# Rescheduling of the last node block's work, the y split and the output epilogue around the second adjacency pass

A Trainium2 kernel in raw Bass, reviewed for correctness before it was run.

## The reference

~~~python
import numpy as np
import jax
import jax.numpy as jnp
def _softmax(x, axis=-1):
    return jax.nn.softmax(x, axis=axis)
def _gelu(x):
    return jax.nn.gelu(x, approximate=True)
def _silu(x):
    return jax.nn.silu(x)
def _sigmoid(x):
    return jax.nn.sigmoid(x)
def _layernorm(x, axis=-1, eps=1e-05):
    m = jnp.mean(x, axis=axis, keepdims=True)
    v = jnp.var(x, axis=axis, keepdims=True)
    return (x - m) / jnp.sqrt(v + eps)
def _scatter_add(tgt, idx, src, axis=0):
    return tgt.at[idx].add(src)
def _segment_sum(src, seg, n):
    return jax.ops.segment_sum(src, seg, n)
kernel_name = 'mk_adj_preln_d2_adj_r2_fa40a3'
def setup_inputs(seed: int=0):
    np.random.seed(seed)
    _w = jnp.asarray
    def _rec_inputs():
        import jax
        import jax.numpy as jnp
        _gk = jax.random.key(seed)
        x = -0.0005207 + 1.001 * jax.random.normal(jax.random.fold_in(_gk, 1), (4096, 128), jnp.float32)
        _a = jax.random.bernoulli(jax.random.fold_in(_gk, 2), 0.000488281, (4096, 4096))
        _a = jnp.logical_or(_a, jnp.eye(4096, dtype=bool))
        _af = _a.astype(jnp.float32)
        _af = _af * jax.random.uniform(jax.random.fold_in(_gk, 3), (4096, 4096), jnp.float32, 0.05, 1)
        adj = _af
        return (x, adj)
    x, adj = _rec_inputs()
    def _L0_gnn_setup():
        import jax, jax.numpy as jnp
        import numpy as np
        N = 4096
        D = 128
        L = 3
        def _cxin_conv(x, a, eps, W, b):
            ax = a @ x
            h = ax + (1.0 + eps[0]) * ax
            for i in range(L):
                h = jax.nn.relu(h @ W[i].T + b[i])
            return h
        key = jax.random.key(seed)
        ks = jax.random.split(key, 8)
        s = 1.0 / np.sqrt(D)
        return {'x1': jax.random.normal(ks[0], (N, D), jnp.float32), 'x2': jax.random.normal(ks[1], (N, D), jnp.float32), 'G1': jax.random.uniform(ks[2], (N, N), jnp.float32), 'G2': jax.random.uniform(ks[3], (N, N), jnp.float32), 'eps1': jnp.zeros((1,), jnp.float32), 'eps2': jnp.zeros((1,), jnp.float32), 'W1': jax.random.normal(ks[4], (L, D, D), jnp.float32) * s, 'b1': jnp.zeros((L, D), jnp.float32), 'W2': jax.random.normal(ks[5], (L, D, D), jnp.float32) * s, 'b2': jnp.zeros((L, D), jnp.float32), 'Wm': jax.random.normal(ks[6], (D, 2 * D), jnp.float32) * (1.0 / np.sqrt(2 * D)), 'bm': jnp.zeros((D,), jnp.float32)}
    _L0_gnn_all = _L0_gnn_setup()
    _L0_gnn_in = {k: v for k, v in _L0_gnn_all.items() if k in ('x2', 'eps1', 'eps2', 'W1', 'b1', 'W2', 'b2', 'Wm', 'bm')}
    del _L0_gnn_all
    def _L1_gnn_setup():
        import jax, jax.numpy as jnp
        import numpy as np
        N = 10000
        D = 128
        F = 128
        K = F // 8
        key = jax.random.key(seed)
        k1, k2, k3, k4, k5 = jax.random.split(key, 5)
        h = jax.random.normal(k1, (N, D), dtype=jnp.float32)
        adj = jax.random.uniform(k2, (N, N), dtype=jnp.float32)
        W1 = jax.random.normal(k3, (D, K), dtype=jnp.float32) * 0.05
        W2 = jax.random.normal(k4, (K, D, F), dtype=jnp.float32) * 0.05
        b = jax.random.normal(k5, (K, F), dtype=jnp.float32) * 0.05
        return {'h': h, 'adj': adj, 'W1': W1, 'W2': W2, 'b': b}
    _L1_gnn_all = _L1_gnn_setup()
    _L1_gnn_in = {k: v for k, v in _L1_gnn_all.items() if k in ('W1', 'W2', 'b')}
    del _L1_gnn_all
    return {'x': x, 'adj': adj, 'L0_gnn_x2': _L0_gnn_in['x2'], 'L0_gnn_eps1': _L0_gnn_in['eps1'], 'L0_gnn_eps2': _L0_gnn_in['eps2'], 'L0_gnn_W1': _L0_gnn_in['W1'], 'L0_gnn_b1': _L0_gnn_in['b1'], 'L0_gnn_W2': _L0_gnn_in['W2'], 'L0_gnn_b2': _L0_gnn_in['b2'], 'L0_gnn_Wm': _L0_gnn_in['Wm'], 'L0_gnn_bm': _L0_gnn_in['bm'], 'L1_gnn_W1': _L1_gnn_in['W1'], 'L1_gnn_W2': _L1_gnn_in['W2'], 'L1_gnn_b': _L1_gnn_in['b']}
def reference(x, adj, L0_gnn_x2, L0_gnn_eps1, L0_gnn_eps2, L0_gnn_W1, L0_gnn_b1, L0_gnn_W2, L0_gnn_b2, L0_gnn_Wm, L0_gnn_bm, L1_gnn_W1, L1_gnn_W2, L1_gnn_b):
    import jax
    import jax.numpy as jnp
    def _L0_gnn_ref(x1, x2, G1, G2, eps1, eps2, W1, b1, W2, b2, Wm, bm):
        import jax, jax.numpy as jnp
        import numpy as np
        N = 4096
        D = 128
        L = 3
        def _cxin_conv(x, a, eps, W, b):
            ax = a @ x
            h = ax + (1.0 + eps[0]) * ax
            for i in range(L):
                h = jax.nn.relu(h @ W[i].T + b[i])
            return h
        out1 = _cxin_conv(x1, G1, eps1, W1, b1)
        out2 = _cxin_conv(x2, G2, eps2, W2, b2)
        merged = jnp.concatenate((out1, out2), axis=1)
        return merged @ Wm.T + bm
    def _L1_gnn_ref(h, adj, W1, W2, b):
        import jax, jax.numpy as jnp
        import numpy as np
        N = 10000
        D = 128
        F = 128
        K = F // 8
        node = h @ W1
        hw = jnp.einsum('nc,kcf->nkf', h, W2)
        x = jnp.einsum('nk,nkf->nf', node, hw)
        x = adj @ x
        x = x + node @ b
        return jax.nn.relu(x)
    h = jnp.maximum(_layernorm(x, axis=-1), 0.0)
    x = x + _L0_gnn_ref(h, L0_gnn_x2, adj, adj, L0_gnn_eps1, L0_gnn_eps2, L0_gnn_W1, L0_gnn_b1, L0_gnn_W2, L0_gnn_b2, L0_gnn_Wm, L0_gnn_bm)
    h = jnp.maximum(_layernorm(x, axis=-1), 0.0)
    x = x + _L1_gnn_ref(h, adj, L1_gnn_W1, L1_gnn_W2, L1_gnn_b)
    return x
_drawn_inputs = setup_inputs
def setup_inputs(seed=0):
    import zlib
    import numpy as np
    out = dict(_drawn_inputs(seed))
    spreads = {'L0_gnn_b1': (0.0, 0.1), 'L0_gnn_b2': (0.0, 0.1), 'L0_gnn_bm': (0.0, 0.1)}
    factors = {}
    for name, (base, spread) in spreads.items():
        noise = np.random.default_rng([zlib.crc32(name.encode()), seed]).standard_normal(out[name].shape)
        drawn = base * np.exp(spread * noise) if base else spread * noise
        out[name] = jnp.asarray(drawn.astype(out[name].dtype))
    for name, factor in factors.items():
        out[name] = (out[name] * factor).astype(out[name].dtype)
    return out
~~~

## The kernel before

This version passed the check below.

~~~python
from contextlib import ExitStack
import concourse.bass as bass
from concourse import mybir
F32 = mybir.dt.float32
F32R = mybir.dt.float32r
ALU = mybir.AluOpType
ACT = mybir.ActivationFunctionType
P = 128
D = 128
BLOCK = 512
TILES = BLOCK // P
PER_CHUNK = 2
RAW_RING = 8
RING = 4
LAG = 3
LAYERS = 3
BRANCHES = 2
LN_EPS = 1e-5
LN_STEPS = 9
FIRST_PASS = {"mlp": (1, 2, 3), "merge": 5, "turn": 8, "aux": 10, "pair": lambda n: 11 + n // 4}
SECOND_PASS = {"mlp": (3, 5, 8), "merge": 11, "turn": 15, "aux": 17, "pair": lambda n: 18 + n // 3}
def plan(steps):
    by_chunk = {}
    for chunk, step in steps:
        by_chunk.setdefault(chunk, []).append(step)
    return by_chunk
def two_layer_graph_kernel(nc, x, adj_t, x2, square_w, small_w, basis_w, row_w, pair_w, out):
    N = x.shape[0]
    NODE_TILES = N // P
    BLOCKS = N // BLOCK
    CHUNKS = NODE_TILES // PER_CHUNK
    K = basis_w.shape[0]
    QK = BLOCK // D
    QUARTERS = K // QK
    BANKS = TILES * QUARTERS
    AUX = D + K
    PAIRS = BLOCKS // 2
    MERGE = BRANCHES * LAYERS * D
    SUM_STEPS = QUARTERS + 1
    LATE = CHUNKS - BLOCK // P // PER_CHUNK
    opening = ([(0, c) for c in range(LATE)] + [(1, c) for c in range(LATE)]
               + [(0, c) for c in range(LATE, CHUNKS)] + [(1, c) for c in range(LATE, CHUNKS)])
    END_OF_0 = opening.index((0, CHUNKS - 1))
    x_tiles = x.rearrange("(t p) d -> p t d", p=P)
    x2_tiles = x2.rearrange("(t p) d -> p t d", p=P)
    out_tiles = out.rearrange("(b t p) d -> b p t d", p=P, t=TILES)
    x0_dram = nc.dram_tensor("x0_kept", (P, NODE_TILES, D), F32, kind="Internal").ap()
    node_b_dram = nc.dram_tensor("node_b_kept", (P, NODE_TILES, D), F32, kind="Internal").ap()
    BATCHES = (range(0, 1), range(1, 4), range(4, BLOCKS))
    BATCH_OF = [n for n, groups in enumerate(BATCHES) for _ in groups]
    def batch_tiles(n):
        return slice(BATCHES[n][0] * TILES, (BATCHES[n][-1] + 1) * TILES)
    def tiles_of(g):
        return slice(g * TILES, (g + 1) * TILES)
    with ExitStack() as ctx:
        def sb(name, shape, dt=F32, within=ctx):
            return within.enter_context(nc.sbuf_tensor(name, shape, dt))
        def sem(name):
            return ctx.enter_context(nc.semaphore(name))
        adj_raw = sb("adj_raw", [P, RAW_RING, PER_CHUNK * BLOCK])
        adj_hi = sb("adj_hi", [P, RING, PER_CHUNK * BLOCK], F32R)
        adj_lo = sb("adj_lo", [P, RING, PER_CHUNK * BLOCK], F32R)
        h_hi = sb("h_hi", [P, NODE_TILES, D], F32R)
        h_lo = sb("h_lo", [P, NODE_TILES, D], F32R)
        y_hi, y_lo = h_hi, h_lo
        y = sb("y", [P, NODE_TILES, D])
        pair_hi = sb("pair_hi", [P, K * D], F32R)
        pair_lo = sb("pair_lo", [P, K * D], F32R)
        aux_hi = sb("aux_hi", [P, AUX], F32R)
        aux_lo = sb("aux_lo", [P, AUX], F32R)
        square_hi = sb("square_hi", [P, MERGE + BRANCHES * D], F32R)
        square_lo = sb("square_lo", [P, MERGE + BRANCHES * D], F32R)
        small = sb("small", [P, K + BRANCHES * LAYERS])
        basis = sb("basis", [K, D + P])
        rows = sb("rows", [P, D + BRANCHES])
        ident = sb("ident", [P, P])
        ln_eps = sb("ln_eps", [P, 1])
        act_f32 = sb("act_f32", [P, BRANCHES, BLOCK])
        act_hi = sb("act_hi", [P, BRANCHES, BLOCK], F32R)
        act_lo = sb("act_lo", [P, BRANCHES, BLOCK], F32R)
        x0_new = sb("x0_new", [P, TILES, D])
        normed = sb("normed", [P, TILES, D])
        node_b_new = sb("node_b_new", [P, TILES, D])
        h2t_hi = sb("h2t_hi", [P, BLOCK], F32R)
        h2t_lo = sb("h2t_lo", [P, BLOCK], F32R)
        node = sb("node", [P, TILES, K])
        prod = sb("prod", [P, QUARTERS, QK, D])
        psums = sb("psums", [P, QK, D])
        halves = sb("halves", [P, NODE_TILES, 6])
        stat = sb("stat", [P, 8, NODE_TILES])
        var, std, rstd, newton, mean, mean_gap, squares, spare = (stat[:, n, :] for n in range(8))
        with ExitStack() as first_pass:
            x2_hi = sb("x2_hi", [P, NODE_TILES, D], F32R, first_pass)
            x2_lo = sb("x2_lo", [P, NODE_TILES, D], F32R, first_pass)
        x0 = sb("x0", [P, NODE_TILES, D])
        node_b = sb("node_b", [P, NODE_TILES, D])
        biased_y = node_b_new
        out_buf = [x0_new, normed]
        x2_raw = prod[:].rearrange("p q k f -> p q (k f)")
        bank = [ctx.enter_context(nc.psum_tensor(f"bank{n}", [P, BLOCK], F32)) for n in range(8)]
        acc_h, acc_x2 = bank[0], bank[1]
        acc_y = [bank[0], bank[1]]
        mlp_acc = [bank[2], bank[3]]
        pair_acc = bank[4:8]
        merged, turned = bank[4], bank[5]
        out_acc = [bank[6], bank[7]]
        raw_full = [sem(f"raw_full{n}") for n in range(RAW_RING)]
        hi_ready = sem("hi_ready")
        lo_ready = sem("lo_ready")
        chunk_used = sem("chunk_used")
        x_in = [sem(f"x_in{g}") for g in range(BLOCKS)]
        x2_in = [sem(f"x2_in{n}") for n in range(QUARTERS)]
        square_in = sem("square_in")
        small_in = sem("small_in")
        basis_in = sem("basis_in")
        rows_in = sem("rows_in")
        pair_in = sem("pair_in")
        consts = sem("consts")
        ln_step = sem("ln_step")
        ln_root = sem("ln_root")
        normed_ready = sem("normed_ready")
        h_hi_ready = sem("h_hi_ready")
        h_lo_ready = sem("h_lo_ready")
        bm_added = sem("bm_added")
        x2_hi_ready = sem("x2_hi_ready")
        x2_lo_ready = sem("x2_lo_ready")
        scale_ready = sem("scale_ready")
        w1b_done = sem("w1b_done")
        square_hi_ready = sem("square_hi_ready")
        square_lo_ready = sem("square_lo_ready")
        aux_hi_ready = sem("aux_hi_ready")
        aux_lo_ready = sem("aux_lo_ready")
        pair_hi_ready = sem("pair_hi_ready")
        pair_lo_ready = sem("pair_lo_ready")
        acc_h_done = sem("acc_h_done")
        act_f32_ready = [sem(f"act{n}_f32_ready") for n in range(BRANCHES)]
        act_hi_ready = [sem(f"act{n}_hi_ready") for n in range(BRANCHES)]
        act_lo_ready = [sem(f"act{n}_lo_ready") for n in range(BRANCHES)]
        mlp_done = [sem(f"mlp{n}_done") for n in range(BRANCHES)]
        merge_done = sem("merge_done")
        x0_ready = sem("x0_ready")
        x0_stored = sem("x0_stored")
        turn_done = sem("turn_done")
        h2t_hi_ready = sem("h2t_hi_ready")
        h2t_lo_ready = sem("h2t_lo_ready")
        aux_done = sem("aux_done")
        node_ready = sem("node_ready")
        node_b_stored = sem("node_b_stored")
        pair_done = sem("pair_done")
        prod_done = sem("prod_done")
        sum_step = sem("sum_step")
        y_hi_ready = sem("y_hi_ready")
        y_lo_ready = sem("y_lo_ready")
        kept_in = [sem("kept_in0"), sem("kept_in1")]
        accy_out = sem("accy_out")
        back_done = sem("back_done")
        biased = sem("biased")
        out_ready = sem("out_ready")
        out_stored = [sem(f"out_stored{n}") for n in range(2)]
        block = ctx.enter_context(nc.Block())
        @block.sync
        def _(sp):
            def load_chunk(sequence, source, c):
                slot = c % RAW_RING
                sp.dma_start(adj_raw[:, slot, :], adj_t[source, c]).then_inc(raw_full[slot], 16)
            def slot_free(blk, c):
                sp.wait_ge(lo_ready, blk * CHUNKS + c - RAW_RING + 1)
            def load_x(g):
                sp.dma_start(y[:, tiles_of(g), :], x_tiles[:, tiles_of(g), :]).then_inc(x_in[g], 16)
            def load_x2(g):
                if g >= QUARTERS:
                    sp.wait_ge(x2_lo_ready, g - QUARTERS + 1)
                slot = g % QUARTERS
                sp.dma_start(x2_raw[:, slot, :].rearrange("p (t d) -> p t d", t=TILES),
                             x2_tiles[:, tiles_of(g), :]).then_inc(x2_in[slot], 16)
            for g in range(BLOCKS):
                load_x(g)
                if g < QUARTERS:
                    load_x2(g)
                if g == 0:
                    load_chunk(0, 0, 0)
                    load_chunk(0, 0, 1)
                if g == 1:
                    load_chunk(0, 0, 2)
                    load_chunk(0, 0, 3)
            for c in range(RING, CHUNKS):
                if c >= RAW_RING:
                    slot_free(0, c)
                load_chunk(0, 0, c)
                if c >= RAW_RING and c - RAW_RING + QUARTERS < BLOCKS:
                    load_x2(c - RAW_RING + QUARTERS)
            sp.wait_ge(x2_lo_ready, BLOCKS)
            sp.dma_start(prod[:].rearrange("p q k f -> p (q k f)"), pair_w).then_inc(pair_in, 16)
            with sp.Fori(0, BLOCKS - 1) as b:
                for c in range(CHUNKS):
                    slot_free(b + 1, c)
                    load_chunk(b + 1, b + 1, c)
            def load_kept(part, tiles):
                sp.dma_start(x0[:, tiles, :], x0_dram[:, tiles, :]).then_inc(kept_in[part], 16)
                sp.dma_start(node_b[:, tiles, :], node_b_dram[:, tiles, :]).then_inc(kept_in[part], 16)
            LAST = BLOCKS - 1
            for at, (b, c) in enumerate(opening):
                slot_free(BLOCKS, at)
                sp.dma_start(adj_raw[:, at % RAW_RING, :], adj_t[b, c]).then_inc(raw_full[at % RAW_RING], 16)
                if at == RAW_RING + RING:
                    sp.wait_ge(chunk_used, BLOCKS * CHUNKS)
                    sp.wait_ge(x0_stored, 16 * LAST)
                    sp.wait_ge(node_b_stored, 16 * LAST)
                    load_kept(0, slice(0, LAST * TILES))
                if at == 2 * CHUNKS - 4:
                    sp.wait_ge(x0_stored, 16 * BLOCKS)
                    sp.wait_ge(node_b_stored, 16 * BLOCKS)
                    load_kept(1, tiles_of(LAST))
            def store(b, parity):
                sp.wait_ge(out_ready, b + 2)
                sp.dma_start(out_tiles[b], out_buf[parity][:]).then_inc(out_stored[parity], 16)
            def second_pass_block(b, parity):
                for c in range(CHUNKS):
                    slot_free(b + BLOCKS, c)
                    load_chunk(b + BLOCKS, b, c)
                    if c == CHUNKS - 4:
                        store(b - 2, parity)
            with sp.Fori(0, PAIRS - 1) as pair:
                second_pass_block(pair * 2 + 2, 0)
                second_pass_block(pair * 2 + 3, 1)
            store(BLOCKS - 2, 0)
            store(BLOCKS - 1, 1)
            for parity in range(2):
                sp.wait_ge(out_stored[parity], 16 * (PAIRS + 1))
        @block.gpsimd
        def _(pool):
            nc.gpsimd.memset(ln_eps[:], LN_EPS).then_inc(consts, 1)
            nc.gpsimd.memset(ident[:], 0.0).then_inc(consts, 1)
            pool.wait_ge(consts, 2)
            nc.gpsimd.affine_select(out=ident[:], in_=ident[:], compare_op=ALU.not_equal, fill=1.0, base=0,
                                    pattern=[[-1, P]], channel_multiplier=1).then_inc(consts, 1)
            def add_bm(g):
                pool.wait_ge(normed_ready, g + 1)
                bm = rows[:, 0:D].rearrange("p (o d) -> p o d", o=1).to_broadcast([P, TILES, D])
                nc.gpsimd.tensor_tensor(y[:, tiles_of(g), :], y[:, tiles_of(g), :], bm, ALU.add).then_inc(bm_added, 1)
            for g in range(BLOCKS):
                pool.wait_ge(x2_hi_ready, g + 1)
                slot = x2_raw[:, g % QUARTERS, :].rearrange("p (t d) -> p t d", t=TILES)
                nc.gpsimd.tensor_tensor(x2_lo[:, tiles_of(g), :], slot, x2_hi[:, tiles_of(g), :].bitcast(F32),
                                        ALU.subtract).then_inc(x2_lo_ready, 1)
                if g == 0:
                    pool.dma_start(act_f32[:].rearrange("p b n -> p (b n)"), square_w).then_inc(square_in, 16)
                    pool.dma_start(small[:], small_w).then_inc(small_in, 16)
                    pool.dma_start(basis[:], basis_w).then_inc(basis_in, 16)
                    pool.dma_start(rows[:], row_w.rearrange("(o e) -> o e", o=1).to_broadcast([P, D + BRANCHES])
                                   ).then_inc(rows_in, 16)
                if g == 2:
                    pool.wait_ge(rows_in, 16)
                if g >= 2:
                    add_bm(g - 2)
            add_bm(BLOCKS - 2)
            add_bm(BLOCKS - 1)
            for n in range(QUARTERS):
                cols = slice(n * BLOCK, (n + 1) * BLOCK)
                pool.wait_ge(pair_hi_ready, n + 1)
                nc.gpsimd.tensor_tensor(pair_lo[:, cols], prod[:, n, :, :].rearrange("p k f -> p (k f)"),
                                        pair_hi[:, cols].bitcast(F32), ALU.subtract).then_inc(pair_lo_ready, 1)
            nc.gpsimd.memset(psums[:, 0, 0:1], 0.0).then_inc(sum_step, SUM_STEPS)
            def keep(b):
                pool.wait_ge(x0_ready, b + 1)
                pool.wait_ge(node_ready, b * 2 + 2)
                t = bass.ds(b * TILES, TILES)
                pool.dma_start(x0_dram[:, t, :], x0_new[:]).then_inc(x0_stored, 16)
                pool.dma_start(node_b_dram[:, t, :], node_b_new[:]).then_inc(node_b_stored, 16)
            def sum_tile(b, j):
                banks = b * BANKS + j * QUARTERS + 1
                steps = (b * TILES + (j + 1)) * SUM_STEPS
                pool.wait_ge(prod_done, banks + 2)
                pool.wait_ge(sum_step, steps)
                nc.gpsimd.tensor_tensor(psums[:], prod[:, 0], prod[:, 1], ALU.add).then_inc(sum_step, 1)
                for q in range(2, QUARTERS):
                    pool.wait_ge(prod_done, banks + q + 1)
                    pool.wait_ge(sum_step, steps + q - 1)
                    nc.gpsimd.tensor_tensor(psums[:], psums[:], prod[:, q], ALU.add).then_inc(sum_step, 1)
                pool.wait_ge(sum_step, steps + QUARTERS - 1)
                nc.gpsimd.tensor_tensor(psums[:, 0:2], psums[:, 0:2], psums[:, 2:4], ALU.add).then_inc(sum_step, 1)
                pool.wait_ge(sum_step, steps + QUARTERS)
                nc.gpsimd.tensor_tensor(y[:, bass.ds(b * TILES + j, 1), :], psums[:, 0:1], psums[:, 1:2],
                                        ALU.add).then_inc(sum_step, 1)
            with pool.Fori(0, BLOCKS) as b:
                keep(b)
                for j in range(TILES):
                    if j == TILES - 1:
                        pool.wait_ge(x0_stored, b * 16 + 16)
                        pool.wait_ge(node_b_stored, b * 16 + 16)
                    sum_tile(b, j)
        @block.scalar
        def _(sc):
            def adj_hi_part(blk, c, held=True):
                rounds = CHUNKS // RAW_RING
                sc.wait_ge(raw_full[c % RAW_RING], (blk * rounds + c // RAW_RING + 1) * 16)
                if held:
                    sc.wait_ge(chunk_used, blk * CHUNKS + c - RING + 1)
                nc.scalar.activation(adj_hi[:, c % RING, :], adj_raw[:, c % RAW_RING, :], ACT.Copy).then_inc(hi_ready, 1)
            def root(n, tiles=slice(0, TILES)):
                sc.wait_ge(ln_step, n * LN_STEPS + 5)
                nc.scalar.activation(std[:, tiles], var[:, tiles], ACT.Sqrt).then_inc(ln_root, 1)
            def take_act(source, br, func, **affine):
                nc.scalar.activation(act_f32[:, br, :], source, func, **affine).then_inc(act_f32_ready[br], 1)
                nc.scalar.activation(act_hi[:, br, :], source, func, **affine).then_inc(act_hi_ready[br], 1)
            def take_acc(b, br):
                if br == 0:
                    sc.wait_ge(acc_h_done, b + 1)
                else:
                    sc.wait_ge(chunk_used, (b + 1) * CHUNKS)
                take_act((acc_h, acc_x2)[br][:], br, ACT.Copy, scale=rows[:, D + br:D + br + 1])
            def mlp_relu(b, layer):
                for br in range(BRANCHES):
                    sc.wait_ge(mlp_done[br], b * LAYERS + layer + 1)
                    at = K + br * LAYERS + layer
                    take_act(mlp_acc[br][:], br, ACT.Relu, bias=small[:, at:at + 1])
            def take_turned(b):
                sc.wait_ge(turn_done, b + 1)
                nc.scalar.activation(h2t_hi[:], turned[:], ACT.Relu).then_inc(h2t_hi_ready, 1)
            def take_aux(b):
                sc.wait_ge(sum_step, (b * TILES + 1) * SUM_STEPS)
                for half in range(2):
                    got = mlp_acc[half][:, 0:2 * AUX].rearrange("p (t c) -> p t c", t=2)
                    t = slice(2 * half, 2 * half + 2)
                    sc.wait_ge(aux_done, b * 2 + half + 1)
                    nc.scalar.activation(node_b_new[:, t, :], got[:, :, 0:D], ACT.Copy)
                    nc.scalar.activation(node[:, t, :], got[:, :, D:AUX], ACT.Copy).then_inc(node_ready, 1)
            def node_work(b, at):
                return plan([(LAG - 1, lambda: take_acc(b, 0)), (LAG - 1, lambda: take_acc(b, 1))]
                            + [(LAG + at["mlp"][n], lambda n=n: mlp_relu(b, n)) for n in range(LAYERS)]
                            + [(LAG + at["merge"], lambda: root(b + len(BATCHES))),
                               (LAG + at["turn"], lambda: take_turned(b)),
                               (LAG + at["aux"], lambda: take_aux(b))])
            sc.wait_ge(consts, 3)
            nc.scalar.activation(spare[:, 0:1], ln_eps[:], ACT.Sqrt)
            def x2_hi_part(g):
                sc.wait_ge(x2_in[g % QUARTERS], (g // QUARTERS + 1) * 16)
                nc.scalar.activation(x2_hi[:, tiles_of(g), :],
                                     x2_raw[:, g % QUARTERS, :].rearrange("p (t d) -> p t d", t=TILES),
                                     ACT.Copy).then_inc(x2_hi_ready, 1)
            def h_hi_part(g):
                sc.wait_ge(normed_ready, g + 1)
                nc.scalar.activation(h_hi[:, tiles_of(g), :], normed[:], ACT.Relu).then_inc(h_hi_ready, 1)
            x2_hi_part(0)
            root(0, batch_tiles(0))
            for c in range(CHUNKS):
                g = c // 2
                adj_hi_part(0, c, held=c >= RING)
                if c == 0:
                    h_hi_part(0)
                if c == 1:
                    root(1, batch_tiles(1))
                if c == 5:
                    root(2, batch_tiles(2))
                if g + 1 < BLOCKS:
                    if c % 2 == 0:
                        x2_hi_part(g + 1)
                    else:
                        h_hi_part(g + 1)
                if c == 8:
                    sc.wait_ge(square_in, 16)
                    nc.scalar.activation(square_hi[:], act_f32[:].rearrange("p b n -> p (b n)"),
                                         ACT.Copy).then_inc(square_hi_ready, 1)
                if c == 10:
                    sc.wait_ge(small_in, 16)
                    nc.scalar.activation(aux_hi[:, D:AUX], small[:, 0:K], ACT.Copy).then_inc(aux_hi_ready, 1)
                    sc.wait_ge(w1b_done, 1)
                    nc.scalar.activation(aux_hi[:, 0:D], bank[2][:, 0:D], ACT.Copy).then_inc(aux_hi_ready, 1)
            sc.wait_ge(scale_ready, 1)
            sc.wait_ge(square_lo_ready, 1)
            def pair_hi_part():
                sc.wait_ge(pair_in, 16)
                for n in range(QUARTERS):
                    nc.scalar.activation(pair_hi[:, n * BLOCK:(n + 1) * BLOCK],
                                         prod[:, n, :, :].rearrange("p k f -> p (k f)"),
                                         ACT.Copy).then_inc(pair_hi_ready, 1)
            pair_hi_part()
            with sc.Fori(0, BLOCKS - 1) as b:
                work = node_work(b, FIRST_PASS)
                for c in range(CHUNKS):
                    adj_hi_part(b + 1, c)
                    for step in work.get(c, []):
                        step()
            def y_hi_part(g):
                sc.wait_ge(sum_step, (g * TILES + TILES + 1) * SUM_STEPS)
                sc.wait_ge(chunk_used, (BLOCKS - 1) * CHUNKS + (g + 1) * TILES // PER_CHUNK)
                nc.scalar.activation(y_hi[:, tiles_of(g), :], y[:, tiles_of(g), :], ACT.Copy).then_inc(y_hi_ready, 1)
            def take_accy(b, parity, chunks):
                sc.wait_ge(chunk_used, chunks)
                nc.scalar.activation(act_f32[:, parity, :], acc_y[parity][:], ACT.Copy).then_inc(accy_out, 1)
            work = node_work(BLOCKS - 1, SECOND_PASS)
            for at in range(2 * CHUNKS):
                adj_hi_part(BLOCKS, at)
                if at < BLOCKS - 1:
                    y_hi_part(at)
                for step in work.get(at, []):
                    step()
                if at == LATE + LATE - 1:
                    y_hi_part(BLOCKS - 1)
                if at == 2 * CHUNKS - 1:
                    take_accy(0, 0, BLOCKS * CHUNKS + END_OF_0 + 1)
            def second_pass_block(b, parity):
                for c in range(CHUNKS):
                    adj_hi_part(b + BLOCKS, c)
                    if c == LAG - 1:
                        take_accy(b - 1, 1 - parity, (b + BLOCKS) * CHUNKS)
            with sc.Fori(0, PAIRS - 1) as pair:
                second_pass_block(pair * 2 + 2, 0)
                second_pass_block(pair * 2 + 3, 1)
            take_accy(BLOCKS - 1, 1, 2 * BLOCKS * CHUNKS)
        @block.vector
        def _(ve):
            def adj_lo_part(blk, c, held=True):
                ve.wait_ge(hi_ready, blk * CHUNKS + c + 1)
                if held:
                    ve.wait_ge(chunk_used, blk * CHUNKS + c - RING + 1)
                nc.vector.tensor_tensor(adj_lo[:, c % RING, :], adj_raw[:, c % RAW_RING, :],
                                        adj_hi[:, c % RING, :].bitcast(F32), ALU.subtract).then_inc(lo_ready, 1)
            def row_stats(n, rows, tiles):
                at = n * LN_STEPS
                for j in range(tiles.start, tiles.stop):
                    done = nc.vector.bn_stats(halves[:, j, :], rows[:, j, :])
                done.then_inc(ln_step, 1)
                ve.wait_ge(ln_step, at + 1)
                halves_t = halves[:, tiles, :]
                nc.vector.tensor_tensor(mean[:, tiles], halves_t[:, :, 1], halves_t[:, :, 4], ALU.add)
                nc.vector.tensor_tensor(mean_gap[:, tiles], halves_t[:, :, 1], halves_t[:, :, 4], ALU.subtract)
                nc.vector.tensor_tensor(squares[:, tiles], halves_t[:, :, 2], halves_t[:, :, 5],
                                        ALU.add).then_inc(ln_step, 1)
                ve.wait_ge(ln_step, at + 2)
                nc.vector.tensor_scalar(mean[:, tiles], mean[:, tiles], 0.5, None, ALU.mult)
                nc.vector.scalar_tensor_tensor(mean_gap[:, tiles], mean_gap[:, tiles], 0.25, mean_gap[:, tiles],
                                               ALU.mult, ALU.mult).then_inc(ln_step, 1)
                ve.wait_ge(ln_step, at + 3)
                nc.vector.scalar_tensor_tensor(squares[:, tiles], squares[:, tiles], 1.0 / D, mean_gap[:, tiles],
                                               ALU.mult, ALU.add).then_inc(ln_step, 1)
                ve.wait_ge(ln_step, at + 4)
                nc.vector.tensor_scalar(var[:, tiles], squares[:, tiles], LN_EPS, None, ALU.add).then_inc(ln_step, 1)
            def row_scale(n, tiles):
                at = n * LN_STEPS + 5
                r, t = rstd[:, tiles], newton[:, tiles]
                ve.wait_ge(ln_root, n + 1)
                nc.vector.reciprocal(r, std[:, tiles]).then_inc(ln_step, 1)
                ve.wait_ge(ln_step, at + 1)
                nc.vector.tensor_tensor(t, r, r, ALU.mult).then_inc(ln_step, 1)
                ve.wait_ge(ln_step, at + 2)
                nc.vector.scalar_tensor_tensor(t, t, -0.5, var[:, tiles], ALU.mult, ALU.mult).then_inc(ln_step, 1)
                ve.wait_ge(ln_step, at + 3)
                nc.vector.scalar_tensor_tensor(r, t, 1.5, r, ALU.add, ALU.mult).then_inc(ln_step, 1)
                ve.wait_ge(ln_step, at + 4)
            def normalize(rows, tiles):
                for j in range(TILES):
                    col = slice(tiles.start + j, tiles.start + j + 1)
                    done = nc.vector.tensor_scalar(normed[:, j, :], rows[:, tiles.start + j, :], mean[:, col],
                                                   rstd[:, col], ALU.subtract, ALU.mult)
                done.then_inc(normed_ready, 1)
            def act_lo_part(b, n):
                for br in range(BRANCHES):
                    ve.wait_ge(act_f32_ready[br], b * (LAYERS + 1) + n + 1)
                    ve.wait_ge(act_hi_ready[br], b * (LAYERS + 1) + n + 1)
                    nc.vector.tensor_tensor(act_lo[:, br, :], act_f32[:, br, :], act_hi[:, br, :].bitcast(F32),
                                            ALU.subtract).then_inc(act_lo_ready[br], 1)
            def add_residual(b):
                ve.wait_ge(merge_done, b + 1)
                ve.wait_ge(sum_step, (b * TILES + 1) * SUM_STEPS)
                nc.vector.tensor_tensor(x0_new[:], merged[:].rearrange("p (t d) -> p t d", t=TILES),
                                        y[:, bass.ds(b * TILES, TILES), :], ALU.add).then_inc(x0_ready, 1)
                ve.wait_ge(x0_ready, b + 1)
                row_stats(b + len(BATCHES), x0_new[:], slice(0, TILES))
            def scale_x0(b):
                row_scale(b + len(BATCHES), slice(0, TILES))
                normalize(x0_new[:], slice(0, TILES))
            def h2t_lo_part(b):
                ve.wait_ge(h2t_hi_ready, b + 1)
                nc.vector.scalar_tensor_tensor(h2t_lo[:], turned[:], 0.0, h2t_hi[:].bitcast(F32), ALU.max,
                                               ALU.subtract).then_inc(h2t_lo_ready, 1)
            def weigh(b, n):
                j, q = n // QUARTERS, n % QUARTERS
                ve.wait_ge(pair_done, b * BANKS + n + 1)
                ve.wait_ge(node_ready, b * 2 + j // 2 + 1)
                ve.wait_ge(sum_step, (b * TILES + j) * SUM_STEPS + max(q, 1))
                coef = node[:, j, q * QK:(q + 1) * QK].rearrange("p (k o) -> p k o", o=1).to_broadcast([P, QK, D])
                nc.vector.tensor_tensor(prod[:, q], pair_acc[q][:].rearrange("p (k f) -> p k f", k=QK), coef,
                                        ALU.mult).then_inc(prod_done, 1)
            def node_work(b, at, end):
                return plan([(LAG, lambda: act_lo_part(b, 0))]
                            + [(LAG + at["mlp"][n], lambda n=n: act_lo_part(b, n + 1)) for n in range(LAYERS)]
                            + [(LAG + at["merge"], lambda: add_residual(b)),
                               (LAG + at["merge"] + 1, lambda: scale_x0(b)),
                               (LAG + at["turn"], lambda: h2t_lo_part(b))]
                            + [(min(LAG + at["pair"](n), end), lambda n=n: weigh(b, n)) for n in range(BANKS)])
            nc.vector.memset(spare[:, 1:2], 0.0).then_inc(prod_done, 1)
            nc.vector.memset(spare[:, 2:3], 0.0).then_inc(out_ready, 1)
            for parity in range(2):
                nc.vector.memset(spare[:, 3 + parity:4 + parity], 0.0).then_inc(out_stored[parity], 16)
            def x_stats(n):
                for g in BATCHES[n]:
                    ve.wait_ge(x_in[g], 16)
                row_stats(n, y[:], batch_tiles(n))
            def h_lo_part(g):
                ve.wait_ge(h_hi_ready, g + 1)
                nc.vector.scalar_tensor_tensor(h_lo[:, tiles_of(g), :], normed[:], 0.0,
                                               h_hi[:, tiles_of(g), :].bitcast(F32), ALU.max,
                                               ALU.subtract).then_inc(h_lo_ready, 1)
            x_stats(0)
            row_scale(0, batch_tiles(0))
            normalize(y[:], tiles_of(0))
            for c in range(CHUNKS):
                g = c // 2
                adj_lo_part(0, c, held=c >= RING)
                if c == 0:
                    h_lo_part(0)
                    x_stats(1)
                if c == 1:
                    row_scale(1, batch_tiles(1))
                if c == 4:
                    x_stats(2)
                if c == 5:
                    row_scale(2, batch_tiles(2))
                if c % 2 == 0 and g > 0:
                    h_lo_part(g)
                if c % 2 == 1 and g + 1 < BLOCKS:
                    ve.wait_ge(h_lo_ready, g + 1)
                    normalize(y[:], tiles_of(g + 1))
            ve.wait_ge(rows_in, 16)
            nc.vector.tensor_scalar(rows[:, D:D + BRANCHES], rows[:, D:D + BRANCHES], 2.0, None,
                                    ALU.add).then_inc(scale_ready, 1)
            ve.wait_ge(square_hi_ready, 1)
            nc.vector.tensor_tensor(square_lo[:], act_f32[:].rearrange("p b n -> p (b n)"),
                                    square_hi[:].bitcast(F32), ALU.subtract).then_inc(square_lo_ready, 1)
            ve.wait_ge(aux_hi_ready, 2)
            nc.vector.tensor_tensor(aux_lo[:, D:AUX], small[:, 0:K], aux_hi[:, D:AUX].bitcast(F32), ALU.subtract)
            nc.vector.tensor_tensor(aux_lo[:, 0:D], bank[2][:, 0:D], aux_hi[:, 0:D].bitcast(F32),
                                    ALU.subtract).then_inc(aux_lo_ready, 1)
            ve.wait_ge(bm_added, BLOCKS)
            with ve.Fori(0, BLOCKS - 1) as b:
                work = node_work(b, FIRST_PASS, CHUNKS - 1)
                for c in range(CHUNKS):
                    adj_lo_part(b + 1, c)
                    for step in work.get(c, []):
                        step()
            def y_lo_part(g):
                ve.wait_ge(y_hi_ready, g + 1)
                nc.vector.tensor_tensor(y_lo[:, tiles_of(g), :], y[:, tiles_of(g), :],
                                        y_hi[:, tiles_of(g), :].bitcast(F32), ALU.subtract).then_inc(y_lo_ready, 1)
            def finish(b, parity):
                t = bass.ds(b * TILES, TILES)
                ve.wait_ge(back_done, b + 1)
                nc.vector.tensor_tensor(biased_y[:], out_acc[parity][:].rearrange("p (t d) -> p t d", t=TILES),
                                        node_b[:, t, :], ALU.add).then_inc(biased, 1)
                ve.wait_ge(biased, b + 1)
                ve.wait_ge(out_stored[parity], (b - parity) * 8 + 16)
                nc.vector.scalar_tensor_tensor(out_buf[parity][:], biased_y[:], 0.0, x0[:, t, :], ALU.max,
                                               ALU.add).then_inc(out_ready, 1)
            work = node_work(BLOCKS - 1, SECOND_PASS, 2 * CHUNKS - 1)
            for at in range(2 * CHUNKS):
                adj_lo_part(BLOCKS, at)
                if at < BLOCKS - 1:
                    y_lo_part(at)
                for step in work.get(at, []):
                    step()
                if at == LATE + LATE - 1:
                    y_lo_part(BLOCKS - 1)
            for part in range(2):
                ve.wait_ge(kept_in[part], 32)
            finish(0, 0)
            def second_pass_block(b, parity):
                for c in range(CHUNKS):
                    adj_lo_part(b + BLOCKS, c)
                    if c == LAG + 2:
                        finish(b - 1, 1 - parity)
            with ve.Fori(0, PAIRS - 1) as pair:
                second_pass_block(pair * 2 + 2, 0)
                second_pass_block(pair * 2 + 3, 1)
            finish(BLOCKS - 1, 1)
        @block.tensor
        def _(pe):
            def exact(acc, hi, lo, right_hi, right_lo, start, stop):
                nc.tensor.matmul(acc, hi, right_hi, start=start, stop=False)
                nc.tensor.matmul(acc, hi, right_lo, start=False, stop=False)
                return nc.tensor.matmul(acc, lo, right_hi, start=False, stop=stop)
            def times_adj(acc, hi, lo, c, slot):
                for n in range(PER_CHUNK):
                    k = c * PER_CHUNK + n
                    cols = slice(n * BLOCK, (n + 1) * BLOCK)
                    done = exact(acc[:], hi[:, k, :], lo[:, k, :], adj_hi[:, slot, cols], adj_lo[:, slot, cols],
                                 start=(k == 0), stop=(k == NODE_TILES - 1))
                return done
            def first_pass_chunk(blk, c, before=None):
                pe.wait_ge(lo_ready, blk * CHUNKS + c + 1)
                if c == 0 and before is not None:
                    pe.wait_ge(act_hi_ready[0], before * (LAYERS + 1) + 1)
                done = times_adj(acc_h, h_hi, h_lo, c, c % RING)
                if c == CHUNKS - 1:
                    done.then_inc(acc_h_done, 1)
                if c == 0 and before is not None:
                    pe.wait_ge(act_hi_ready[1], before * (LAYERS + 1) + 1)
                times_adj(acc_x2, x2_hi, x2_lo, c, c % RING).then_inc(chunk_used, 1)
            def first_chunk_of_all():
                pe.wait_ge(lo_ready, 1)
                pe.wait_ge(x2_lo_ready, 1)
                times_adj(acc_x2, x2_hi, x2_lo, 0, 0)
                pe.wait_ge(h_lo_ready, 1)
                times_adj(acc_h, h_hi, h_lo, 0, 0).then_inc(chunk_used, 1)
            def mlp_layer(b, layer):
                for br in range(BRANCHES):
                    w = slice((br * LAYERS + layer) * D, (br * LAYERS + layer + 1) * D)
                    pe.wait_ge(act_lo_ready[br], b * (LAYERS + 1) + layer + 1)
                    exact(mlp_acc[br][:], square_hi[:, w], square_lo[:, w], act_hi[:, br, :], act_lo[:, br, :],
                          start=True, stop=True).then_inc(mlp_done[br], 1)
            def merge(b):
                for br in range(BRANCHES):
                    pe.wait_ge(act_lo_ready[br], (b + 1) * (LAYERS + 1))
                pe.wait_ge(prod_done, b * BANKS + 1)
                for j in range(TILES):
                    cols = slice(j * P, (j + 1) * P)
                    for br in range(BRANCHES):
                        w = slice(MERGE + br * D, MERGE + (br + 1) * D)
                        done = exact(merged[:, cols], act_hi[:, br, cols], act_lo[:, br, cols], square_hi[:, w],
                                     square_lo[:, w], start=(br == 0), stop=(br == BRANCHES - 1))
                done.then_inc(merge_done, 1)
            def turn(b):
                pe.wait_ge(normed_ready, b + BLOCKS + 1)
                for j in range(TILES):
                    done = nc.tensor.transpose(turned[:, j * P:(j + 1) * P], normed[:, j, :], ident[:])
                done.then_inc(turn_done, 1)
            def aux(b):
                pe.wait_ge(h2t_lo_ready, b + 1)
                for j in range(TILES):
                    at = (j % 2) * AUX
                    cols = slice(j * P, (j + 1) * P)
                    done = exact(mlp_acc[j // 2][:, at:at + AUX], h2t_hi[:, cols], h2t_lo[:, cols], aux_hi[:],
                                 aux_lo[:], start=True, stop=True)
                    if j % 2 == 1:
                        done.then_inc(aux_done, 1)
            def pair_bank(b, n):
                j, q = n // QUARTERS, n % QUARTERS
                cols, part = slice(j * P, (j + 1) * P), slice(q * BLOCK, (q + 1) * BLOCK)
                if n >= QUARTERS:
                    pe.wait_ge(prod_done, b * BANKS + n - QUARTERS + 2)
                exact(pair_acc[q][:], h2t_hi[:, cols], h2t_lo[:, cols], pair_hi[:, part], pair_lo[:, part],
                      start=True, stop=True).then_inc(pair_done, 1)
            def node_work(b, at):
                return plan([(at["mlp"][n], lambda n=n: mlp_layer(b, n)) for n in range(LAYERS)]
                            + [(at["merge"], lambda: merge(b)),
                               (at["turn"], lambda: turn(b)),
                               (at["aux"], lambda: aux(b))]
                            + [(at["pair"](n), lambda n=n: pair_bank(b, n)) for n in range(BANKS)])
            first_chunk_of_all()
            for c in range(1, CHUNKS):
                if c % 2 == 0:
                    pe.wait_ge(h_lo_ready, c // 2 + 1)
                    pe.wait_ge(x2_lo_ready, c // 2 + 1)
                first_pass_chunk(0, c)
                if c == 4:
                    pe.wait_ge(basis_in, 16)
                    nc.tensor.matmul(bank[2][:, 0:D], basis[:, D:D + P], basis[:, 0:D], start=True,
                                     stop=True).then_inc(w1b_done, 1)
            pe.wait_ge(square_lo_ready, 1)
            pe.wait_ge(aux_lo_ready, 1)
            with pe.Fori(0, BLOCKS - 1) as b:
                work = node_work(b, FIRST_PASS)
                for c in range(CHUNKS):
                    first_pass_chunk(b + 1, c, before=b)
                    if c == FIRST_PASS["pair"](0):
                        pe.wait_ge(pair_lo_ready, QUARTERS)
                    for step in work.get(c, []):
                        step()
            def second_pass_chunk(parity, c, at, used):
                pe.wait_ge(lo_ready, used + 1)
                times_adj(acc_y[parity], y_hi, y_lo, c, at % RING).then_inc(chunk_used, 1)
            def turn_back(b, parity):
                pe.wait_ge(accy_out, b + 1)
                pe.wait_ge(out_ready, b - parity + 1)
                for j in range(TILES):
                    cols = slice(j * P, (j + 1) * P)
                    done = nc.tensor.transpose(out_acc[parity][:, cols], act_f32[:, parity, cols], ident[:])
                done.then_inc(back_done, 1)
            work = node_work(BLOCKS - 1, SECOND_PASS)
            for at, (b, c) in enumerate(opening):
                if c % 2 == 0:
                    pe.wait_ge(y_lo_ready, c // 2 + 1)
                if c == 0:
                    pe.wait_ge(act_hi_ready[b], (BLOCKS - 1) * (LAYERS + 1) + 1)
                second_pass_chunk(b, c, at, BLOCKS * CHUNKS + at)
                for step in work.get(at, []):
                    step()
            turn_back(0, 0)
            def second_pass_block(b, parity):
                for c in range(CHUNKS):
                    second_pass_chunk(parity, c, c, (b + BLOCKS) * CHUNKS + c)
                    if c == 1:
                        turn_back(b - 1, 1 - parity)
            with pe.Fori(0, PAIRS - 1) as pair:
                second_pass_block(pair * 2 + 2, 0)
                second_pass_block(pair * 2 + 3, 1)
            turn_back(BLOCKS - 1, 1)
def kernel(**inputs):
    import numpy as np
    import concourse.bacc as bacc
    from concourse.bass_utils import run_bass_kernel_spmd
    def plain(a):
        return np.ascontiguousarray(a)
    adj = np.asarray(inputs["adj"])
    n = adj.shape[0]
    blocks, chunks = n // BLOCK, n // (P * PER_CHUNK)
    adj_t = adj.reshape(blocks, BLOCK, chunks, PER_CHUNK, P).transpose(0, 2, 4, 3, 1)
    w1, w2 = np.asarray(inputs["L0_gnn_W1"]), np.asarray(inputs["L0_gnn_W2"])
    wm = np.asarray(inputs["L0_gnn_Wm"])
    node_w = np.asarray(inputs["L1_gnn_W1"])
    arrays = {
        "x": plain(inputs["x"]),
        "adj_t": plain(adj_t).reshape(blocks, chunks, P, PER_CHUNK * BLOCK),
        "x2": plain(inputs["L0_gnn_x2"]),
        "square_w": plain(np.concatenate([w1.transpose(2, 0, 1).reshape(D, -1), w2.transpose(2, 0, 1).reshape(D, -1),
                                          wm[:, :D].T, wm[:, D:].T], axis=1)),
        "small_w": plain(np.concatenate([node_w, np.asarray(inputs["L0_gnn_b1"]).T,
                                         np.asarray(inputs["L0_gnn_b2"]).T], axis=1)),
        "basis_w": plain(np.concatenate([np.asarray(inputs["L1_gnn_b"]), node_w.T], axis=1)),
        "row_w": plain(np.concatenate([np.asarray(inputs["L0_gnn_bm"]), np.asarray(inputs["L0_gnn_eps1"]),
                                       np.asarray(inputs["L0_gnn_eps2"])])),
        "pair_w": plain(np.asarray(inputs["L1_gnn_W2"]).transpose(1, 0, 2)).reshape(D, -1),
    }
    nc = bacc.Bacc("TRN2", target_bir_lowering=False, num_devices=1)
    args = [nc.dram_tensor(name, a.shape, mybir.dt.from_np(a.dtype), kind="ExternalInput").ap()
            for name, a in arrays.items()]
    out = nc.dram_tensor("out", (n, D), F32, kind="ExternalOutput").ap()
    two_layer_graph_kernel(nc, *args, out)
    result = run_bass_kernel_spmd(nc, [arrays], core_ids=[0])
    return result.results[0]["out"]
~~~

## The change

The change smooths the hand-over from the first adjacency pass to the second. The last block's MLP, merge, transpose, aux and pair steps each start one chunk earlier, with the pair banks spread at about two and a half per chunk. The hi/lo split of `y` is spaced out so that each group is made just before the tensor engine reads it. The bias, ReLU and residual epilogue runs one block later on the vector engine, so that it finds its transposed result already waiting, and an explicit wait protects its shared scratch buffer.

~~~diff
--- before.py
+++ after.py
@@ -17,9 +17,9 @@
 BRANCHES = 2
 LN_EPS = 1e-5
 LN_STEPS = 9
 FIRST_PASS = {"mlp": (1, 2, 3), "merge": 5, "turn": 8, "aux": 10, "pair": lambda n: 11 + n // 4}
-SECOND_PASS = {"mlp": (3, 5, 8), "merge": 11, "turn": 15, "aux": 17, "pair": lambda n: 18 + n // 3}
+SECOND_PASS = {"mlp": (2, 4, 7), "merge": 10, "turn": 14, "aux": 16, "pair": lambda n: 17 + n * 2 // 5}
 def plan(steps):
     by_chunk = {}
     for chunk, step in steps:
         by_chunk.setdefault(chunk, []).append(step)
@@ -40,8 +40,9 @@
     LATE = CHUNKS - BLOCK // P // PER_CHUNK
     opening = ([(0, c) for c in range(LATE)] + [(1, c) for c in range(LATE)]
                + [(0, c) for c in range(LATE, CHUNKS)] + [(1, c) for c in range(LATE, CHUNKS)])
     END_OF_0 = opening.index((0, CHUNKS - 1))
+    y_parts_at = [0, 1] + [2 * g - 1 for g in range(2, BLOCKS - 1)] + [2 * LATE - 1]
     x_tiles = x.rearrange("(t p) d -> p t d", p=P)
     x2_tiles = x2.rearrange("(t p) d -> p t d", p=P)
     out_tiles = out.rearrange("(b t p) d -> b p t d", p=P, t=TILES)
     x0_dram = nc.dram_tensor("x0_kept", (P, NODE_TILES, D), F32, kind="Internal").ap()
@@ -390,14 +391,12 @@
                 nc.scalar.activation(act_f32[:, parity, :], acc_y[parity][:], ACT.Copy).then_inc(accy_out, 1)
             work = node_work(BLOCKS - 1, SECOND_PASS)
             for at in range(2 * CHUNKS):
                 adj_hi_part(BLOCKS, at)
-                if at < BLOCKS - 1:
-                    y_hi_part(at)
+                if at in y_parts_at:
+                    y_hi_part(y_parts_at.index(at))
                 for step in work.get(at, []):
                     step()
-                if at == LATE + LATE - 1:
-                    y_hi_part(BLOCKS - 1)
                 if at == 2 * CHUNKS - 1:
                     take_accy(0, 0, BLOCKS * CHUNKS + END_OF_0 + 1)
             def second_pass_block(b, parity):
                 for c in range(CHUNKS):
@@ -545,8 +544,9 @@
                                         y_hi[:, tiles_of(g), :].bitcast(F32), ALU.subtract).then_inc(y_lo_ready, 1)
             def finish(b, parity):
                 t = bass.ds(b * TILES, TILES)
                 ve.wait_ge(back_done, b + 1)
+                ve.wait_ge(out_ready, b + 1)
                 nc.vector.tensor_tensor(biased_y[:], out_acc[parity][:].rearrange("p (t d) -> p t d", t=TILES),
                                         node_b[:, t, :], ALU.add).then_inc(biased, 1)
                 ve.wait_ge(biased, b + 1)
                 ve.wait_ge(out_stored[parity], (b - parity) * 8 + 16)
@@ -554,25 +554,23 @@
                                                ALU.add).then_inc(out_ready, 1)
             work = node_work(BLOCKS - 1, SECOND_PASS, 2 * CHUNKS - 1)
             for at in range(2 * CHUNKS):
                 adj_lo_part(BLOCKS, at)
-                if at < BLOCKS - 1:
-                    y_lo_part(at)
+                if at in y_parts_at:
+                    y_lo_part(y_parts_at.index(at))
                 for step in work.get(at, []):
                     step()
-                if at == LATE + LATE - 1:
-                    y_lo_part(BLOCKS - 1)
             for part in range(2):
                 ve.wait_ge(kept_in[part], 32)
-            finish(0, 0)
             def second_pass_block(b, parity):
                 for c in range(CHUNKS):
                     adj_lo_part(b + BLOCKS, c)
-                    if c == LAG + 2:
-                        finish(b - 1, 1 - parity)
+                    if c == 1:
+                        finish(b - 2, parity)
             with ve.Fori(0, PAIRS - 1) as pair:
                 second_pass_block(pair * 2 + 2, 0)
                 second_pass_block(pair * 2 + 3, 1)
+            finish(BLOCKS - 2, 0)
             finish(BLOCKS - 1, 1)
         @block.tensor
         def _(pe):
             def exact(acc, hi, lo, right_hi, right_lo, start, stop):
~~~

## The check

The check is the build for the chip, then a run in the instruction-level simulator with its race detector on. The run must end, and the outputs must be finite and agree with the reference within bounds. The ways it can end:

A. it passes
B. a data race: two accesses to the same memory (SBUF, PSUM or DRAM) that nothing orders, a PSUM bank conflict among them
C. a semaphore race: a wait that different increments can meet, or an increment or clear that is not ordered with a wait and can change what the wait sees
D. deadlock or hang: instructions wait on each other for ever, whether the build finds the cycle, the simulator stops, or the run times out
E. NaN or inf turns up in an output or on the way
F. wrong values: finite, but they differ from the reference by more than the check allows
G. a read of memory that was never written or still holds another tile's data, or an access out of bounds
H. the build refuses the kernel: no space, an operand or instruction that the hardware rules do not allow, or a check of the builder such as low-precision accumulation
I. the chip stops the program with an error

## The review, before the run

Constants: BLOCKS=8, CHUNKS=16, LATE=14, RING=4, SUM_STEPS=5, BANKS=16. The opening has 32 steps and chunks (0,14) and (0,15) fall at 28 and 29.

**y split.** `y_parts_at` is [0,1,3,5,7,9,11,27]: eight distinct entries, one per group. The tensor engine waits `y_lo_ready >= c//2+1` at even c. It needs group 1 at step 2, group 2 at 4, group 6 at 12 and group 7 at 28. The vector engine delivers them at 1, 3, 11 and 27, always earlier. Scalar and vector use the same list, so `y_hi_ready >= g+1` still names the right group. The overwrite of `h_hi` keeps its wait, `chunk_used >= 112+2(g+1)`.

**Group 7.** `y_hi_part(7)` needs `sum_step >= 165`, so every `weigh(7,n)` must come first. `17 + n*2//5` gives 23 for n=15, hence vector step 26, before step 27.

**Deadlock in the opening.** `adj_lo_part` at step s needs `chunk_used >= 128+s-3`, which is chunk s-4. A tensor step t issues its chunk before its work, so scalar and vector can reach step t+4.
- mlp at 2, 4, 7 waits on vector steps 3, 5, 7.
- merge at 10 waits on vector step 10, turn at 14 on step 14, and aux at 16 on step 17.
- Scalar relu at 5, 7, 10 waits on tensor steps 2, 4, 7.
- `pair_bank(n)` waits on `weigh(n-4)`: bank 4 (step 18) on vector step 20, bank 7 (19) on 21, bank 12 (21) on 23, bank 15 (23) on 24.

All are within t+4. Scalar `take_aux` at 19 precedes the first `weigh` at 20.

**PSUM.** Banks 4 and 5 pass from merged/turned to pair banks behind `normed_ready` and `h2t_lo_ready`. Banks 6 and 7 pass to `out_acc` only after `y_lo_ready >= 8`, which the vector engine posts after `weigh(7,15)`. The mlp banks are rewritten only after `act_lo_ready`, which follows the scalar read.

**Epilogue coverage.** Blocks 2..7 run `finish(0..5)`, and the tail runs `finish(6,0)` and `finish(7,1)`. Each occurs once with parity b%2. The loop's slice start is `(pair*2+2-2)*4`, in range.

**Epilogue waits.** This is the place that deserves the least trust.
- After `finish(b)`, `out_ready` is b+2, because of the initial memset.
- `turn_back(b,0)` waits for b+1, which is `finish(b-1)`. For b=2 it stands after chunk 1 of block 3 on the tensor engine, while `finish(1,1)` stands after chunk 1 of block 3 on vector. From the tensor engine that finish needs only `back_done >= 2`, posted in block 2, so there is no cycle. The same holds for b=4 and b=6.
- `turn_back(b,1)` waits for b, which is `finish(b-2)`, the last reader of that bank. `turn_back(7,1)` needs 7, posted by `finish(5,1)` in block 7.
- SP `store(b-2)` at chunk 12 needs `out_ready >= b`, and the vector engine posts it at chunk 1 of the same block.
- `finish(6,0)` needs `out_stored[0] >= 64`: 16 plus stores 0, 2, 4. `finish(7,1)` needs 64 from 16 plus stores 1, 3, 5. The final waits of 80 match 16+4·16.

**Shared scratch.** `biased_y` has one buffer, and the tail finishes are now back to back. The new `ve.wait_ge(out_ready, b + 1)` makes the next write follow the previous read's completion. For b=0 the memset satisfies it. Only the vector engine increments `out_ready`, so the wait is unambiguous.

**Other reuse.**
- `x0_new` and `node_b_new` are overwritten only after both `kept_in` waits, which follow the store semaphores.
- `normed` as `out_buf[1]` follows the tensor engine's last transpose through `back_done`.
- `act_f32[parity]` is rewritten by `take_accy` after a `chunk_used` later than the previous `turn_back` on that parity.
- `finish(b-2,parity)` and the neighbouring `turn_back(b-1,1-parity)` use different banks.

**Numerics, shapes and space.** No operand, dtype or allocation changes, and accumulation order within each output is the same.

Chances: A 94%, B 2%, C 0.5%, D 1.5%, E 0.3%, F 0.7%, G 0.4%, H 0.5%, I 0.1%.
Forecast: A.

## The result

The version passed the check.

## An earlier try

An earlier version of this change failed with a data race:

~~~text
RaceCondition: Single-core race (core 0)
WRITE(node_b_new) without proper synchronization with prior op READ(node_b_new) which is DVE instruction #751, but this WRITE is only synchronized with DVE instructions through #750.
Prior Instruction I-2450 : DVE TensorScalarPtr wait:S[out_stored0]>=64 out=[dt.float32@x0_new_set:[[512, 128], [1, 512]]] in=[dt.float32@node_b_new_set:[[512, 128], [1, 512]], 0, dt.float32@x0_set+3072:[[4096, 128], [1, 512]]] op0=AluOpType.max reverse0=False op1=AluOpType.add reverse1=False apply_transpose=False is_tensor_scalar_addr=False is_scalar_tensor_tensor=True is_tensor_tensor_scan=False negate_second_output=False  update:S[out_ready]++1
Current Instruction I-2452 : DVE TensorTensor wait:S[back_done]>=8 out=[dt.float32@node_b_new_set:[[512, 128], [1, 512]]] in=[dt.float32@bank7_set:[[512, 128], [1, 512]], dt.float32@node_b_set+3584:[[4096, 128], [1, 512]]] op=AluOpType.add  update:S[biased]++1
~~~

From that version to this one:

~~~diff
--- before.py
+++ after.py
@@ -545,6 +545,7 @@
             def finish(b, parity):
                 t = bass.ds(b * TILES, TILES)
                 ve.wait_ge(back_done, b + 1)
+                ve.wait_ge(out_ready, b + 1)
                 nc.vector.tensor_tensor(biased_y[:], out_acc[parity][:].rearrange("p (t d) -> p t d", t=TILES),
                                         node_b[:, t, :], ALU.add).then_inc(biased, 1)
                 ve.wait_ge(biased, b + 1)
~~~

## Which parts matter

Each of these was run through the same check:

- the change without its part at lines 21 to 21 (from `SECOND_PASS = {"mlp": (3, 5, 8), "merge": 11, "turn": 15, "aux": 17, "`) of the kernel before: passed the check
- the change without its part at lines 549 to 549 (from `nc.vector.tensor_tensor(biased_y[:], out_acc[parity][:].rearrange("p (`) of the kernel before: failed with a data race ("RaceCondition: Single-core race (core 0) / WRITE(node_b_new) without proper synchronization with prior op READ(node_b_new) which is DVE instruction #751, but this WRITE is only synchronized with DVE instructions through #750. / Prior Instruction I-2450 : DVE TensorScalarPtr wait:S[out_stored0]>=64 out=[dt.float32@x0_new_set:[[512, 128], [1, 512]]] in=[dt.float32@node_b_new_set:[[512, 128], [1, 512]], 0, dt.float32@x0_set+3072:[[4096, 128], [1, 512]]] op0=AluOpType.max reverse0=False op1=AluOpType.add reverse1=False apply_transpose=False is_tensor_scalar_")

## Why

The runs single out one line: `ve.wait_ge(out_ready, b + 1)` in `finish`. The earlier try lacked only that line and failed. The run that drops it from this version failed with the same race. With it, the check passes.

**Scratch buffer.** `biased_y` is `node_b_new`, one buffer for every `finish`. The first instruction of `finish` writes it and the second reads it. The failing write waits `S[back_done]>=8`, so b=7. The prior read waits `S[out_stored0]>=64`, which is (6-0)*8+16, so b=6. The offsets 3072 = 6*512 and 3584 = 7*512 agree. The pair is therefore `finish(BLOCKS - 2, 0)` followed by `finish(BLOCKS - 1, 1)`, which now stand back to back after the loop.

No older wait covers that read.
- `back_done >= 8` comes from `turn_back(7,1)`. That waits for `accy_out >= 8`, which the scalar engine posts after the last chunk, and for `out_ready >= b - parity + 1` = 7, posted by `finish(5,1)`. The chunks before it carry `lo_ready` values posted before either tail `finish`.
- `biased >= 7`, inside `finish(6,0)`, proves only that the write of the buffer ended. This fits the message's "only synchronized with DVE instructions through #750", with the read at #751.
- `out_stored[1]` is waited for after the write in question.

The count of the new wait is exact. `out_ready` starts at 1 from the memset, so after `finish(b-1)` it is b+1. A wait for `out_ready >= b` would be met at b=7 by `finish(5,1)` and leave the race (not run). The wait cannot hang: `finish(b-1)` stands earlier in the same stream.

**Why the older placement passed without it.** There `finish(6,0)` stood at chunk 5 of the last block, and ten `adj_lo_part` calls followed before `finish(7,1)`. By the code, `adj_lo_part` waits for `chunk_used` of the chunk four back, and the tensor engine posts that only after `lo_ready`. From the fifth of those calls on (chunk 10, which waits for chunk 6), the vector engine thus learns that one of its own instructions after the `finish` has ended. The same chain covers neighbouring `finish` calls inside the new loop, so the added wait matters at the tail. The one race reported there agrees, though a race detector may stop at its first finding.

**Output banks.** `turn_back(b,1)` waits for `out_ready >= b`, which is `finish(b-2)`, the last reader of that bank. `turn_back(b,0)` waits for b+1, which is `finish(b-1)`. For b=2 the tensor engine reaches it after chunk 1 of block 3. The vector engine posts it after chunk 1 of block 3, and what that `finish` awaits from the tensor engine is `back_done >= 2`, posted in block 2. No cycle forms.

**y split and new table.** `y_parts_at` is [0,1,3,5,7,9,11,27], one step ahead of the tensor engine's first wait for each group, except group 0, which is made and awaited at step 0. Group 7 needs `sum_step >= 165`, hence every `weigh` of the last block. The last bank is placed at 17 + 15*2//5 = 23, so its `weigh` stands at vector step 26. The y part now runs before the table's work in the same step. Were the last bank at 24, `y_lo_part(7)` would stand before `weigh(7,15)` at step 27. It would wait for the scalar engine, which waits for the sum fed by that `weigh`: a deadlock (not run). The old table also ends at 18 + 15//3 = 23, and the run with the old table passed. The new table is thus not needed for correctness.

**Not settled.** The spaced y split and the delayed `finish` were not run apart from each other. Nothing shown gives the time gained.

## On a chip

The added wait orders the scratch reuse and the simulator run passed, but no chip run is shown. The Trainium skill, page "VectorE: DVE Perf Modes", reports stale same-engine reads after an unsynchronised write on trn2; it gives no measurement of a write by one instruction after a read by an earlier one, so whether the version without the wait would go wrong on silicon rests on nothing shown.

## The review in hindsight

The review was right, and the deciding step is under "Shared scratch": "`biased_y` has one buffer, and the tail finishes are now back to back. The new `ve.wait_ge(out_ready, b + 1)` makes the next write follow the previous read's completion." The earlier try and the run without that line failed on exactly this pair. It also checked that the memset satisfies b=0 and that only the vector engine raises `out_ready`, which closes the semaphore question.

The place it named as least trusted, the epilogue waits, is where the failing variant breaks. Its figure of vector step 26 before step 27 for the last `weigh` is the margin that keeps the last y group from deadlock, and it is correct.

It did not show which older waits fail to cover the tail pair, nor why neighbouring finishes in the loop need no such wait. That would have shown the line to be necessary rather than merely sufficient, but it did not affect the forecast.

## What to carry to other kernels

When a step that reuses one scratch buffer is moved, list what stood between two successive calls: other work's waits may have been ordering them by accident. Check the loop tail separately, because calls placed back to back there lose that cover. Running on the same engine was not enough for the race detector. The wait must cover the completion of the last reader, not just of the instruction that filled the buffer.
